# A change to a kernel

A Trainium2 kernel in raw Bass. Each change is traced through the code before it is run; then its result is given, and at the end why.

## The inputs

From the reference program:

~~~python
kernel_name = 'mk_flamingo_gated_d1_seqx_r4_8d9d30'
~~~

The reference program's inputs, by name, type and shape:

~~~text
x: float32 [2, 1024, 256]
ctx_1024: float32 [2, 77, 256]
mask_BxS_ff1: float32 [2, 1024]
mask_BxS2_ik0: int32 [2, 77]
g_xattn: float32 [1]
g_ffn: float32 [1]
L0_xattn_Ws: float32 [256, 256]
L0_xattn_W: float32 [256, 256]
L0_xattn_w: float32 [256, 1]
L0_xattn_b: float32 [1, 256]
L0_xattn_Wcw: float32 [1, 256]
L0_xattn_bcw: float32 [1]
L0_xattn_Wcb: float32 [1, 256]
L0_xattn_bcb: float32 [1]
L0_ffn_router_w: float32 [8, 256]
L0_ffn_w1: float32 [8, 1024, 256]
L0_ffn_w2: float32 [8, 256, 1024]
~~~

## The kernel

This version passes the check below. Parts that the changes do not touch are left out, as marked.

~~~python
from contextlib import ExitStack
import concourse.bass as bass
from concourse import mybir
ALU = mybir.AluOpType
ACT = mybir.ActivationFunctionType
AX = mybir.AxisListType
F32 = mybir.dt.float32
I32 = mybir.dt.int32
U32 = mybir.dt.uint32
P = 128
B, S, D, T = 2, 1024, 256, 77
E, H = 8, 1024
DC, HC = D // P, H // P
NTOK = B * S
QT = 512
NQ, TPQ = NTOK // QT, QT // P
CG = 4
RS = -(-T // CG)
TP = RS * CG
NBLK = RS * DC
HB = 4
# ... lines 22 to 24 left out
TABLES = (5, 6, 8)
BASE = (0, 5, 11, 19)
SURE = 19
def worst_case():
    lost = {0}
    for n, q, base in zip(TABLES, (1, 2, 3), BASE):
        after = set()
# ... lines 32 to 41 left out
    return SURE + max((2 * NTOK - P * SURE + w + E * (P - 1)) // P for w in lost)
NT = worst_case()
NT_LAST = NT - SURE
TABLES = TABLES + (NT_LAST,)
CAP = NTOK + P
PADROW = E * CAP
NROWS = PADROW + P
# ... lines 49 to 56 stand in the diff
    def __call__(self, ins, first=None):
        self.n += 1
# ... lines 59 to 65 stand in the diff
    with ExitStack() as ctx:
        def sb(name, shape, dt=F32):
            return ctx.enter_context(nc.sbuf_tensor(name, shape, dt))
        def sem(name):
            return ctx.enter_context(nc.semaphore(name))
        w1_st = sb("w1_st", [P, 2, DC, H])
        w2_sb = sb("w2_sb", [P, E, HC, D])
        featT = sb("featT", [P, DC, NQ, QT])
        hbuf = sb("hbuf", [P, HB, CG, QT])
        x_res = sb("x_res", [P, TPQ, D])
        text = sb("text", [P, DC * (D + B * TP)])
        rows = sb("rows", [P, TPQ, ROW])
        W_sb = sb("W_sb", [P, DC, D])
        sc = sb("sc", [P, TPQ, TP])
        tmp = sb("tmp", [P, 2, TPQ, TP])
        rhoT = tmp[:].rearrange("p a t c -> p (a t c)")[:, 0:QT]
        ident = sb("ident", [P, P])
        before = sb("before", [P, P])
        ones = sb("ones", [P, P])
        wpad = sb("wpad", [P, DC, 64])
        txtb = sb("txtb", [P, DC, B, TP])
        cwb = sb("cwb", [P, B, 2, TP])
        mneg = sb("mneg", [P, B, TP])
        cols = sb("cols", [P, 4, DC])
# ... lines 90 to 94 left out
        mv = sb("mv", [P, NTOK // P, 2])
        var = sb("var", [P, TPQ])
        rstd = sb("rstd", [P, NTOK // P])
# ... lines 98 to 128 left out
        full_i = sb("full_i", [P, E], I32)
# ... lines 130 to 144 left out
        tab_e = sb("tab_e", [P, NT], I32)
        tab_r = sb("tab_r", [P, NT], I32)
        tab_o = sb("tab_o", [P, NT, E])
        pad_r = sb("pad_r", [P, E], I32)
        pad = sb("pad", [P, ROW])
# ... lines 150 to 159 stand in the diff
        ctx_sb = text[:, DC * D:DC * (D + B * TP)].rearrange("p (c t) -> p c t", c=DC)
        wrep = x_res[:].rearrange("p t d -> p (t d)")[:, 0:2 * DC * P].rearrange("p (k c m) -> p k c m", k=2, c=DC)
        mask_i = sc[:, 0:B, :].bitcast(I32)
        xn = rows[:, :, 0:D]
        scratch = nc.dram_tensor("row_scratch", [NROWS, ROW], F32, kind="Internal").ap()
        def bank(name, n=1):
            return ctx.enter_context(nc.psum_tensor(name, [P, n * 512], F32))
        rho = [bank("rho0"), bank("rho1")]
        misc = [bank("misc0"), bank("misc1")]
        h_ps = bank("h_ps", 2)
        lg_bank = bank("lg_bank")
        y_bank = bank("y_bank")
# ... lines 172 to 177 stand in the diff
        fill_in = sem("fill_in")
        pads_in = sem("pads_in")
        pool_const = sem("pool_const")
# ... lines 181 to 183 left out
        setup_sb = sem("setup_sb")
# ... lines 185 to 191 left out
        xn_ok = sem("xn_ok")
        xnT_ps_ok = sem("xnT_ps_ok")
        xnT_sb_ok = sem("xnT_sb_ok")
        feat_ps_ok = sem("feat_ps_ok")
        feat_sb_ok = sem("feat_sb_ok")
        sum_ok = sem("sum_ok")
# ... lines 198 to 207 left out
        x1_out = sem("x1_out")
# ... lines 209 to 219 left out
        xs_in = [sem("xs_in" + str(n)) for n in range(4)]
        w1_in = [sem("w1_in0"), sem("w1_in1")]
        xsT_ok = sem("xsT_ok")
        h_ps_ok = sem("h_ps_ok")
        hg_ok = sem("hg_ok")
        meta_ok = sem("meta_ok")
        y_ps_ok = sem("y_ps_ok")
        y_ok = sem("y_ok")
        added = sem("added")
        N_CONST = 4
        POOL_CONSTS = 11
        DVE_CONSTS = 5
        x_rows = x.rearrange("b s d -> (b s) d").rearrange("(t p) d -> p t d", p=P)
        out_rows = out.rearrange("(t p) d -> p t d", p=P)
        PE_P = {13 * k + d: (k + 1, s) for k in range(NQ - 1)
                for d, s in ((1, "turn"), (4, "project0"), (6, "project1"), (7, "route"))}
        PE_P[0] = (0, "route")
        DVE_P = {13 * k + d: (k + 1, s) for k in range(NQ - 1)
                 for d, s in ((0, "stats"), (3, "norm"), (6, "turned"), (9, "projected0"), (11, "projected1"))}
        DVE_P[38] = (NQ - 1, "routed")
        PE_S = {4: "count"}
        ACT_S = [{}, {(1, 2): "exp", (3, 0): "tanh", (5, 2): "exp_router"},
                 {(2, 1): "exp", (4, 0): "tanh", (6, 1): "exp_router"},
# ... lines 243 to 254 stand in the diff
        for name, places in (("up0", UP), ("up1", tuple(u + 2 for u in UP)), ("down0", DOWN), ("down1", tuple(d + 2 for d in DOWN))):
            for i, g in enumerate(places):
                if g < LAST:
                    PE_TILE.setdefault(g, []).append((name, i))
        ACT_TILE = {g: i for i, g in enumerate(GELU) if g < LAST}
        DVE_TILE = {}
        for name, places in (("x", XOUT), ("y", YOUT)):
# ... lines 262 to 280 stand in the diff
            sp.dma_start(W_sb[:], W.rearrange("(c p) e -> p c e", p=P)).then_inc(W_in, 16)
            sp.dma_start(mask_i[:, :, 0:T], mask.partition_broadcast(P)).then_inc(consts_in, 16)
# ... lines 283 to 289 stand in the diff
            sp.wait_ge(pool_const, POOL_CONSTS)
            sp.dma_start(scratch[PADROW:NROWS, :], pad[:]).then_inc(fill_in, 16)
            def res_load(q):
                if q == 0:
                    sp.wait_ge(setup_ps, 4)
                else:
                    sp.wait_ge(x1_out, 16 * q)
                    sp.wait_ge(x2_ok, q)
                sp.dma_start(x_res[:], x_rows[:, TPQ * q:TPQ * (q + 1), :]).then_inc(xres_in, 16)
            def x1_store(q):
                sp.wait_ge(x1_ok, q + 1)
                sp.dma_start(out_rows[:, TPQ * q:TPQ * (q + 1), :], x_res[:]).then_inc(x1_out, 16)
            def pads(nth):
                sp.wait_ge(padrow_ok, nth + 1)
# ... lines 304 to 326 stand in the diff
                for i in tiles:
                    xs_load(i, i % 4)
            def weights_of(*tiles):
# ... lines 330 to 393 stand in the diff
            g.memset(negh[:], -0.5).then_inc(pool_const, 1)
            g.memset(ident[:], 0.0).then_inc(pool_const, 1)
            g.memset(ones[:], 1.0).then_inc(pool_const, 1)
            pool.wait_ge(pool_const, 3)
            g.affine_select(out=ident[:], in_=ident[:], compare_op=ALU.not_equal, fill=1.0, base=0,
                            pattern=[[-1, P]], channel_multiplier=1).then_inc(pool_const, 1)
            g.affine_select(out=before[:], in_=ones[:], compare_op=ALU.is_gt, fill=0.0, base=0,
                            pattern=[[1, P]], channel_multiplier=-1).then_inc(pool_const, 1)
            g.iota(tokid[:], pattern=[[P, NTOK // P]], base=0, channel_multiplier=1).then_inc(pool_const, 1)
            g.iota(iota8[:], pattern=[[1, E]], base=0, channel_multiplier=0,
                   allow_small_or_imprecise_dtypes=True).then_inc(pool_const, 1)
            g.iota(iotan[:], pattern=[[1, NT_LAST]], base=0, channel_multiplier=0,
                   allow_small_or_imprecise_dtypes=True).then_inc(pool_const, 1)
            g.memset(pad[:], 0.0).then_inc(pool_const, 1)
            g.iota(iota16[:], pattern=[[0, 2], [1, E]], base=0, channel_multiplier=0,
                   allow_small_or_imprecise_dtypes=True).then_inc(pool_const, 1)
            pool.wait_ge(pool_const, 9)
            g.iota(pad[:, D:D + 1].bitcast(I32), pattern=[[0, 1]], base=NTOK,
                   channel_multiplier=1).then_inc(pool_const, 1)
            pool.wait_ge(pool_const, POOL_CONSTS)
            pool.dma_start(out[NTOK:NTOK + P, :], pad[:, 0:D]).then_inc(added, 16)
            for q in range(NQ):
                pool.wait_ge(var1_ok, q + 1)
                g.tensor_tensor(rstd[:, TPQ * q:TPQ * (q + 1)], var[:], negh[:], ALU.pow).then_inc(rstd1_ok, 1)
# ... lines 418 to 420 left out
            def scatter(q):
                pool.wait_ge(pool_const, POOL_CONSTS)
                if q:
                    for i in range(BASE[q] - 4, BASE[q]):
                        pool.wait_ge(xs_in[i % 4], 80 * (i // 4 + 1))
                pool.wait_ge(rows_ok, q + 1)
                for t in range(TPQ):
                    for k in range(2):
# ... lines 429 to 474 stand in the diff
                if m:
                    h = hbuf[:, k % HB, 0:m, :]
                    ins = s.activation(h, h, ACT.Tanh)
                    if m == n:
                        ins.then_inc(h_ok, 1)
# ... lines 480 to 486 stand in the diff
                        ins.then_inc(h_ok, 1)
                    if (k, at) in ACT_S[q]:
                        settle(ACT_S[q][k, at], q - 1)
            def settle(step, q):
                if step == "exp":
                    act.wait_ge(shifted_ok, q + 1)
                    s.activation(sc[:], sc[:], ACT.Exp).then_inc(exp_ok, 1)
                elif step == "tanh":
                    act.wait_ge(ws_ok, q + 1)
                    s.activation(wt[:], ws[:], ACT.Tanh).then_inc(wt_ok, 1)
                elif step == "exp_router":
                    act.wait_ge(pick_ok, q + 1)
# ... lines 499 to 505 stand in the diff
                for k in range(NBLK):
                    tanh_block(q, k, q // 2)
                    if NBLK * q + k in ACT_TILE:
                        i = ACT_TILE[NBLK * q + k]
                        gelu(i, i % 2)
            gelu(13, 1)
            settle("exp", NQ - 1)
# ... lines 513 to 551 stand in the diff
                    e = int(step[-1])
                    pe.wait_ge(xnT_sb_ok, DC * (q + 1))
                    for c in range(DC):
                        ins = t.matmul(misc[e][:], W_sb[:, c, e * P:(e + 1) * P], xnT[:, c, :],
                                       start=(c == 0), stop=(c == DC - 1))
                    ins.then_inc(feat_ps_ok, 1)
            def route(q):
                pe.wait_ge(xnT_sb_ok, DC * (q + 1))
                for n in range(TPQ):
                    at = (TPQ * q + n) * E
                    for c in range(DC):
                        ins = t.matmul(lg_bank[:, at:at + E], xnT[:, c, n * P:(n + 1) * P], rT[:, c, :],
                                       start=(c == 0), stop=(c == DC - 1))
                ins.then_inc(route_ps_ok, 1)
            def rho_block(q, k):
                r, c = k // DC, k % DC
                pe.wait_ge(h_ok, NBLK * q + k + 1)
                n = CG if r < RS - 1 else T - CG * (RS - 1)
                for j in range(n):
                    last = r == RS - 1 or (r == RS - 2 and j >= T - CG * (RS - 1))
                    ins = t.matmul(rho[q % 2][32 * j:32 * j + 32, :], wpad[:, c, 31 - r:63 - r], hbuf[:, k % HB, j, :],
                                   start=(k == 0), stop=(last and c == DC - 1), skip_group_check=True)
                ins.then_inc(h_used, 1)
            def settle(step, q):
                if step == "turn_scores":
                    pe.wait_ge(rhoT_ok, q + 1)
                    for n in range(TPQ):
                        ins = t.transpose(misc[0][:, n * P:(n + 1) * P], rhoT[:, n * P:(n + 1) * P], ident[:])
                    ins.then_inc(rho_ps_ok, 1)
                elif step == "count":
                    pe.wait_ge(pick_ok, q + 1)
                    m = pick[:, 2].rearrange("p t e -> p (t e)")
                    t.matmul(misc[1][:, 0:TPQ * E], before[:], m, start=True, stop=True)
                    t.matmul(misc[1][:, TPQ * E:2 * TPQ * E], ones[:], m, start=True,
                             stop=True).then_inc(count_ps_ok, 1)
            def up(i, par, count, half):
# ... lines 588 to 594 stand in the diff
                        ins = t.matmul(h_ps[:, k * P:(k + 1) * P],
                                       w1_st[:, par, c, k * P:(k + 1) * P], xsT[:, par, :, c, :],
                                       start=(c == 0), stop=(c == DC - 1))
                if half == 1:
                    ins.then_inc(h_ps_ok, 1)
# ... lines 600 to 606 stand in the diff
                                   start=(c == 0), stop=(c == HC - 1))
# ... lines 608 to 614 stand in the diff
                    settle("turn_scores", q - 1)
                for k in range(NBLK):
                    todo = PE_TILE.get(NBLK * q + k, ())
# ... lines 618 to 623 left out
                    if q == 0 and k in PE_P:
                        if k == 0:
                            pe.wait_ge(consts_in, 16 * N_CONST)
                        if PE_P[k][1] == "route":
                            route(PE_P[k][0])
                        else:
                            prepare(PE_P[k][1], PE_P[k][0])
                    if q and k in PE_S:
                        settle(PE_S[k], q - 1)
                    for name, i in todo:
                        if name in ("up0", "up1"):
# ... lines 635 to 649 stand in the diff
            gate_projections()
            quarter(0)
            pe.wait_ge(feat_sb_ok, DC * NQ)
            pe.wait_ge(w_in, 16 * E)
            for q in range(1, NQ):
                quarter(q)
            e = expert(12)
# ... lines 657 to 671 stand in the diff
        @block.vector
        def _(dve):
            v = nc.vector
            loaded = (consts_in, 16 * N_CONST)
            v.memset(wpad[:], 0.0).then_inc(dve_const, 1)
            ctx4 = ctx_sb.rearrange("p c (b t) -> p (c b) t", b=B)
            v.memset(ctx4[:, :, T:TP], 0.0).then_inc(dve_const, 1)
            v.memset(mneg[:, :, T:TP], FILL).then_inc(dve_const, 1)
            def constants():
                dve.wait_ge(consts_in, 16 * N_CONST)
                dve.wait_ge(dve_const, 1)
                for c in range(DC):
                    v.tensor_copy(wpad[:, c, 31:32], cols[:, 0, c:c + 1])
                v.tensor_scalar(mneg[:, :, 0:T], mask_i[:, :, 0:T], 1.0, NEG, ALU.subtract,
                                ALU.mult).then_inc(dve_const, 1)
                dve.wait_ge(pool_const, POOL_CONSTS)
                for k in range(2):
                    for c in range(DC):
                        ins = v.tensor_scalar(wrep[:, k, c, :], ones[:], cols[:, 2 + k, c:c + 1], None, ALU.mult)
                ins.then_inc(dve_const, 1)
                v.tensor_scalar(region[:], iota8[:], float(CAP), None, ALU.mult)
# ... lines 693 to 713 stand in the diff
                        ins = v.bn_aggr(mv[:, TPQ * q + n, :], stats[:, n, :])
                    ins.then_inc(mv_ok, 1)
                    dve.wait_ge(mv_ok, q + 1)
                    v.tensor_scalar(var[:], mv[:, TPQ * q:TPQ * (q + 1), 1], EPS, None, ALU.add).then_inc(var1_ok, 1)
                elif step == "norm":
# ... lines 719 to 727 stand in the diff
                    v.tensor_copy(lg_n[:].rearrange("p t e -> p (t e)"), lg_bank[:, 0:NTOK // P * E]).then_inc(route_ok, 1)
                    dve.wait_ge(route_ok, 1)
# ... lines 730 to 742 stand in the diff
                    ins = v.tensor_scalar(hbuf[:, k % HB, j:j + 1, :], featT[:, c, q:q + 1, :],
                                          txtb[:, c, bb, CG * r + j:CG * r + j + 1], None, ALU.add)
                ins.then_inc(sum_ok, 1)
            link = Link(dve, s_link, 0)
            tlink = Link(dve, r_link, 0)
            def settle(step, q, bb):
                def wide(a, n, axis=2):
                    shape = list(a.shape)
                    shape.insert(axis, n)
                    return a.unsqueeze(axis).to_broadcast(shape)
                if step == "scores_out":
                    dve.wait_ge(h_used, NBLK * (q + 1))
                    v.tensor_copy(rhoT, rho[q % 2][:]).then_inc(rhoT_ok, 1)
                elif step == "mask":
                    dve.wait_ge(rho_ps_ok, q + 1)
                    scores = misc[0][:].rearrange("p (n j r) -> p n r j", n=TPQ, j=CG)[:, :, 0:RS, :]
                    m = wide(mneg[:, bb if isinstance(bb, int) else bass.ds(bb, 1), :].rearrange(
                        "p (r j) -> p r j" if isinstance(bb, int) else "p o (r j) -> p (o r) j", j=CG), TPQ, 1)
                    link(v.tensor_tensor(sc[:].rearrange("p n (r j) -> p n r j", j=CG), scores, m, ALU.add))
                    link(v.tensor_reduce(mx[:], sc[:], AX.X, ALU.max))
                    v.tensor_tensor(sc[:], sc[:], wide(mx[:], TP), ALU.subtract).then_inc(shifted_ok, 1)
# ... lines 764 to 775 left out
                elif step == "affine":
                    at = slice(TPQ * q, TPQ * (q + 1))
# ... lines 778 to 849 left out
            def ranks(q):
# ... lines 851 to 865 left out
                tlink(v.scalar_tensor_tensor(place_at[:, E:2 * E], shift[:], float(P), start[:], ALU.mult, ALU.add))
            def table(q):
                n, at = TABLES[q], BASE[q]
# ... lines 869 to 872 left out
                v.scalar_tensor_tensor(what[:, 0, 0:n, :], tile_no, float(P),
                                       place_at[:].unsqueeze(1).to_broadcast(whole), ALU.mult, ALU.add)
                tlink(v.tensor_tensor(owns[:, 0, 0:n, :], owns[:, 0, 0:n, :], owns[:, 1, 0:n, :], ALU.subtract))
                v.tensor_tensor(what[:, 0, 0:n, :], what[:, 0, 0:n, :], owns[:, 0, 0:n, :], ALU.mult)
                v.tensor_tensor(tab_o[:, at:at + n, :], owns[:, 0, 0:n, 0:E], owns[:, 0, 0:n, E:2 * E], ALU.add)
                tlink(v.tensor_tensor(what[:, 1, 0:n, :], owns[:, 0, 0:n, :],
                                      iota16[:].unsqueeze(1).to_broadcast(whole), ALU.mult))
                tlink(v.tensor_reduce(tabf[:, :, 0:n], what[:, :, 0:n, :], AX.X, ALU.add))
                v.tensor_scalar(tab_r[:, at:at + n], tabf[:, 0, 0:n], float(PADROW), None, ALU.add)
                v.tensor_copy(tab_e[:, at:at + n], tabf[:, 1, 0:n]).then_inc(table_ok, 1)
                if q < NQ - 1:
                    v.tensor_tensor(length[:], end[:], first[:], ALU.subtract)
                    tlink(v.tensor_scalar(taken[:], first[:], -1.0, float(n), ALU.mult, ALU.add))
                    tlink(v.scalar_tensor_tensor(taken[:], taken[:], 0.0, length[:], ALU.max, ALU.min))
# ... lines 887 to 911 stand in the diff
                        for step in DVE_S[k]:
# ... lines 913 to 976 stand in the diff
    from concourse.bass_utils import run_bass_kernel_spmd
    a = {k: np.ascontiguousarray(v) for k, v in inputs.items()}
    def column(v):
        return v.reshape(DC, P).T
    laid = {
        "x": a["x"],
        "ctxT": a["ctx_1024"].transpose(2, 0, 1).reshape(DC, P, B, T).transpose(1, 0, 2, 3).reshape(P, DC * B, T),
        "mask": a["mask_BxS2_ik0"],
        "columns": np.stack([column(a["L0_xattn_" + n]) for n in ("w", "b", "Wcw", "Wcb")], axis=1),
# ... lines 986 to 989 left out
        "w2": a["L0_ffn_w2"].transpose(2, 0, 1).reshape(HC, P, E, D).transpose(1, 2, 0, 3),
# ... lines 991 to 1001 left out
~~~

## The check

Each version is built for the chip and then run in the instruction-level simulator with its race detector on. The run must end, and the outputs must be finite and agree with the reference within bounds. A version can fail by a data race, a semaphore race, a deadlock, NaN or inf, wrong values, a read of memory that it has not written, or a refusal by the build. The simulator fills memory that was never written with NaN and refuses most reads of bytes that still belong to an earlier tile.

## Change 1, to the kernel above

~~~diff
--- before.py
+++ after.py
@@ -49,8 +49,6 @@
 META = 1 + E
 ROW = D + META
 P_LINKS = 1
-def in_register(eng, value):
-    return value if isinstance(value, int) else eng.to_reg(value)
 class Link:
     def __init__(self, eng, sem, base):
         self.eng, self.sem, self.base, self.n = eng, sem, base, 0
@@ -59,7 +57,6 @@
         ins.then_inc(self.sem, 1)
         value = self.base + self.n
         if first:
-            value = in_register(self.eng, value)
             self.eng.wait_ge(*first)
         self.eng.wait_ge(self.sem, value)
 def flamingo_moe(nc, x, ctxT, mask, columns, scalars, Ws, W, router, w1, w2, out):
@@ -150,10 +147,10 @@
         xs = sb("xs", [P, 4, 4, 2 * 32])
         xmeta = sb("xmeta", [P, 4, META])
         xsT = sb("xsT", [P, 2, 4, DC, 32])
-        meta = sb("meta", [P, 4, 2])
+        meta = sb("meta", [P, 8, 2])
         gates = sb("gates", [P, 2, E])
         hgT = sb("hgT", [P, 2, HC, P])
-        y_sb = sb("y_sb", [P, 2, D])
+        y_sb = sb("y_sb", [P, 4, D])
         xp = hgT[:, 1].rearrange("p c d -> p (c d)").rearrange("p (t d) -> p t d", t=TPQ)
         xnT = hgT[:, 0].rearrange("p c d -> p (c d)").rearrange("p (c k) -> p c k", c=DC)
         Ws_sb = text[:, 0:DC * D].rearrange("p (c d) -> p c d", c=DC)
@@ -172,6 +169,7 @@
         y_ps = y_bank[:, 0:D]
         consts_in = sem("consts_in")
         x_in = sem("x_in")
+        x0_in = [sem("x0_in0"), sem("x0_in1")]
         text_in = sem("text_in")
         W_in = sem("W_in")
         w_in = sem("w_in")
@@ -243,12 +241,11 @@
                  {(2, 1): "exp", (4, 0): "tanh", (6, 1): "exp_router"}]
         DVE_S = {3: ("scores_out",), 4: ("mask",), 5: ("gates",), 6: ("affine",), 7: ("scale", "top2", "x2"),
                  8: ("place",), 10: ("x1",), 12: ("ranks",), 14: ("table",)}
-        UP = (57, 65, 73, 81, 89, 101, 108, 115, 122, 129, 136, 143, 150, 157)
+        UP = (53, 60, 67, 74, 82, 100, 107, 114, 121, 128, 135, 142, 149, 156)
         EARLY = len(UP)
-        TURN = (54,) + tuple(u + 3 for u in UP[:4]) + (98,) + tuple(u + 3 for u in UP[5:])
-        DOWN = tuple(u + 4 for u in UP[1:5]) + (97,) + tuple(u + 4 for u in UP[6:] + (157,))
-        GELU = tuple(u + 6 - (u == 115) for u in UP)
-        XOUT = tuple(t + 4 for t in TURN)
+        DOWN = tuple(u + 4 for u in UP[1:5]) + (90,) + tuple(u + 4 for u in UP[6:])
+        GELU = tuple(u + 6 for u in UP)
+        XOUT = tuple(u + (2 if i in BASE else 0) for i, u in enumerate(UP)) + (157,)
         YOUT = tuple(d + 7 for d in DOWN)
         LAST = NQ * NBLK
         PE_TILE = {}
@@ -262,19 +259,17 @@
             for i, g in enumerate(places):
                 if g < LAST:
                     DVE_TILE.setdefault(g, []).append((name, i))
-        assert [sum(g < LAST for g in at) for at in (UP, DOWN, GELU, XOUT, YOUT)] == [14, 12, 13, 14, 11]
-        DIRECT0 = range(0, NBLK, 3)
+        assert [sum(g < LAST for g in at) for at in (UP, DOWN, GELU, XOUT, YOUT)] == [14, 12, 13, 15, 11]
+        DIRECT0 = range(2, NBLK, 6)
         def summed(q, k):
             n = CG if k // DC < RS - 1 else T - CG * (RS - 1)
             if q == 0:
-                return n, n - (1 if n == CG and k in DIRECT0 else 0)
+                return n, 0 if k < DC else n - (1 if n == CG and k in DIRECT0 else 0)
             return n, n - (3 if k < 6 else 1 if k < 14 else 0)
-        QUADS = (NT - 1 - (SURE + 1)) // 4
-        LOOP_END = SURE + 1 + 4 * QUADS
         block = ctx.enter_context(nc.Block())
         @block.sync
         def _(sp):
-            sp.dma_start(xp, x_rows[:, 0:TPQ, :]).then_inc(x_in, 16)
+            sp.dma_start(xp[:, 0:2], x_rows[:, 0:2, :]).then_inc(x0_in[0], 16)
             sp.dma_start(Ws_sb, Ws.rearrange("(c p) e -> p c e", p=P)).then_inc(text_in, 16)
             sp.dma_start(ctx_sb.rearrange("p c (b t) -> p (c b) t", b=B)[:, :, 0:T], ctxT).then_inc(text_in, 16)
             sp.dma_start(cols[:], columns).then_inc(consts_in, 16)
@@ -283,7 +278,7 @@
             sp.dma_start(gs[:], scalars.partition_broadcast(P)).then_inc(consts_in, 16)
             sp.dma_start(rT[:], router).then_inc(consts_in, 16)
             for q in range(1, NQ):
-                sp.wait_ge(xn_ok, q)
+                sp.wait_ge(xn_ok, TPQ * q)
                 sp.dma_start(xp, x_rows[:, TPQ * q:TPQ * (q + 1), :]).then_inc(x_in, 16)
             for e in range(E):
                 sp.dma_start(w2_sb[:, e], w2[:, e]).then_inc(w_in, 16)
@@ -304,23 +299,23 @@
                 for e in range(E):
                     r = sp.value_load(pad_r[0:1, e:e + 1], min_val=0, max_val=NROWS - P)
                     sp.dma_start(scratch[bass.ds(r, P), :], pad[:]).then_inc(pads_in, 16)
-            def settled(q):
+            def tabled(q):
                 sp.wait_ge(table_ok, q + 1)
+            def there(q):
                 sp.wait_ge(pads_in, 16 * E * (q + 1))
                 sp.wait_ge(scattered, 16 * 2 * TPQ * (q + 1))
-                sp.wait_ge(x1_out, 16 * (q + 1))
             def xs_load(i, slot4):
-                if not (isinstance(i, int) and i < 4):
-                    sp.wait_ge(meta_ok, 2 * i - 6)
-                r = sp.value_load(tab_r[0:1, bass.ds(i, 1)], min_val=0, max_val=NROWS - P)
+                if i >= 4:
+                    sp.wait_ge(meta_ok, 2 * (i - 4) + 2)
+                r = sp.value_load(tab_r[0:1, i:i + 1], min_val=0, max_val=NROWS - P)
                 src = scratch[bass.ds(r, P), 0:D].rearrange("(a j) (b k) -> b j a k", j=32, b=4)
                 for b in range(4):
                     sp.dma_start(xs[32 * b:32 * b + 32, slot4],
                                  src[b]).then_inc(xs_in[slot4], 16)
                 sp.dma_start(xmeta[:, slot4, :], scratch[bass.ds(r, P), D:ROW]).then_inc(xs_in[slot4], 16)
             def w1_load(i, par):
-                e = sp.value_load(tab_e[0:1, bass.ds(i, 1)], min_val=0, max_val=E - 1)
-                if not (isinstance(i, int) and i < 2):
+                e = sp.value_load(tab_e[0:1, i:i + 1], min_val=0, max_val=E - 1)
+                if i >= 2:
                     sp.wait_ge(hg_ok, i - 1)
                 sp.dma_start(w1_st[:, par], w1[:, bass.ds(e, 1)].rearrange("p o c m -> p (o c) m")).then_inc(w1_in[par], 16)
             def rows_of(*tiles):
@@ -330,64 +325,56 @@
                 for i in tiles:
                     w1_load(i, i % 2)
             res_load(0)
+            pads(0)
             x1_store(0)
+            tabled(0)
+            weights_of(0, 1)
+            sp.wait_ge(fill_in, 16)
+            there(0)
+            rows_of(0, 1, 2, 3)
             res_load(1)
-            pads(0)
-            sp.wait_ge(fill_in, 16)
-            settled(0)
-            rows_of(0)
-            weights_of(0)
-            rows_of(1)
-            weights_of(1)
-            rows_of(2, 3)
             weights_of(2)
             rows_of(4)
             weights_of(3, 4)
+            pads(1)
             x1_store(1)
+            tabled(1)
+            weights_of(5, 6)
+            there(1)
+            rows_of(5, 6, 7)
             res_load(2)
-            pads(1)
-            settled(1)
-            rows_of(5)
-            weights_of(5)
-            rows_of(6)
-            weights_of(6)
-            rows_of(7, 8)
+            rows_of(8)
             weights_of(7)
             rows_of(9)
             weights_of(8)
             rows_of(10)
             weights_of(9, 10)
+            pads(2)
             x1_store(2)
+            tabled(2)
+            weights_of(11)
+            there(2)
+            rows_of(11, 12, 13, 14)
+            weights_of(12)
             res_load(3)
-            pads(2)
-            settled(2)
-            rows_of(11)
-            weights_of(11)
-            rows_of(12)
-            weights_of(12)
-            rows_of(13)
+            rows_of(15)
             weights_of(13)
-            rows_of(14, 15)
+            rows_of(16)
             weights_of(14)
-            rows_of(16, 17)
-            weights_of(15)
-            rows_of(18)
-            weights_of(16, 17)
+            rows_of(17, 18)
+            weights_of(15, 16, 17)
             pads(3)
             weights_of(18)
             x1_store(3)
-            settled(3)
-            rows_of(SURE)
-            rows_of(SURE + 1)
-            weights_of(SURE)
-            with sp.Fori(0, QUADS) as n:
-                for u in range(1, 5):
-                    xs_load(SURE + 1 + u + 4 * n, (SURE + 1 + u) % 4)
-                    w1_load(SURE + u + 4 * n, (SURE + u) % 2)
-            for i in range(LOOP_END, NT):
-                if i < NT - 1:
-                    rows_of(i + 1)
+            tabled(3)
+            weights_of(19)
+            there(3)
+            rows_of(19, 20, 21)
+            for i in range(20, NT):
                 weights_of(i)
+                if i + 2 < NT:
+                    rows_of(i + 2)
+            sp.wait_ge(x1_out, 16 * NQ)
         @block.gpsimd
         def _(pool):
             g = nc.gpsimd
@@ -429,46 +416,49 @@
                         g.indirect_dma_start(
                             out=scratch, out_offset=bass.IndirectOffsetOnAxis(ap=slot[:, k, t:t + 1], axis=0),
                             in_=rows[:, t, :], in_offset=None).then_inc(scattered, 16)
-            def add(i, slot4):
-                y_count, add_count = in_register(pool, i + 1), in_register(pool, 16 * (i + 1))
-                pool.wait_ge(pool_const, POOL_CONSTS)
-                pool.wait_ge(y_ok, y_count)
-                pool.wait_ge(added, add_count)
+            def add(i):
+                if i in BASE:
+                    pool.wait_ge(x1_out, 16 * (BASE.index(i) + 1))
+                pool.wait_ge(y_ok, i + 1)
+                pool.wait_ge(added, 16 * (i + 1))
                 g.indirect_dma_start(
-                    out=out, out_offset=bass.IndirectOffsetOnAxis(ap=meta[:, slot4, 0:1].bitcast(I32), axis=0),
-                    in_=y_sb[:, slot4 % 2, :], in_offset=None, compute_op=ALU.add).then_inc(added, 16)
+                    out=out, out_offset=bass.IndirectOffsetOnAxis(ap=meta[:, i % 8, 0:1].bitcast(I32), axis=0),
+                    in_=y_sb[:, i % 4, :], in_offset=None, compute_op=ALU.add).then_inc(added, 16)
             root(0)
             scatter(0)
-            add(0, 0)
-            add(1, 1)
+            add(0)
+            add(1)
+            add(2)
             root(1)
             scatter(1)
-            for i in range(2, 6):
-                add(i, i % 4)
+            add(3)
+            add(4)
+            add(5)
+            add(6)
             root(2)
-            add(6, 2)
             scatter(2)
-            for i in range(7, 12):
-                add(i, i % 4)
+            for i in range(7, 13):
+                add(i)
             root(3)
-            add(12, 0)
-            add(13, 1)
+            add(13)
             scatter(3)
-            for i in range(14, SURE + 1):
-                add(i, i % 4)
-            with pool.Fori(0, QUADS) as n:
-                for u in range(1, 5):
-                    add(SURE + u + 4 * n, (SURE + u) % 4)
-            for i in range(LOOP_END, NT):
-                add(i, i % 4)
+            for i in range(14, NT):
+                add(i)
             pool.wait_ge(added, 16 * (NT + 1))
         @block.scalar
         def _(act):
             s = nc.scalar
+            act.dma_start(xp[:, 2:4], x_rows[:, 2:4, :]).then_inc(x0_in[1], 16)
             act.wait_ge(consts_in, 16 * N_CONST)
             s.activation(tg[:], gs[:, 0:2], ACT.Tanh).then_inc(gate_t, 1)
+            act.wait_ge(xnT_ps_ok, DC)
+            s.activation(xnT[:, 1, :], misc[1][:], ACT.Copy).then_inc(xnT_sb_ok, 1)
+            act.wait_ge(setup_sb, DC)
             def tanh_block(q, k, bb):
-                act.wait_ge(sum_ok, NBLK * q + k + 1)
+                if q == 0 and k < DC:
+                    act.wait_ge(feat_ps_ok, k + 1)
+                else:
+                    act.wait_ge(sum_ok, NBLK * q + k + 1 - DC)
                 n, m = summed(q, k)
                 r, c = k // DC, k % DC
                 at = 0
@@ -480,7 +470,7 @@
                     if (k, at) in ACT_S[q]:
                         settle(ACT_S[q][k, at], q - 1)
                 for j in range(m, n):
-                    ins = s.activation(hbuf[:, k % HB, j, :], featT[:, c, q, :],
+                    ins = s.activation(hbuf[:, k % HB, j, :], featT[:, c, q, :] if q or k >= DC else misc[c][:],
                                        ACT.Tanh, bias=txtb[:, c, bb, CG * r + j:CG * r + j + 1])
                     at += 1
                     if j == n - 1:
@@ -499,7 +489,7 @@
                     s.activation(dl[:], dl[:], ACT.Exp).then_inc(rexp_ok, 1)
             def gelu(i, par):
                 act.wait_ge(h_ps_ok, i + 1)
-                if not (isinstance(i, int) and i < 2):
+                if i >= 2:
                     act.wait_ge(y_ps_ok, i - 1)
                 s.activation(hgT[:, par].rearrange("p c k -> p (c k)"), h_ps[:], ACT.Gelu).then_inc(hg_ok, 1)
             for q in range(NQ):
@@ -513,39 +503,38 @@
             settle("tanh", NQ - 1)
             gelu(14, 0)
             settle("exp_router", NQ - 1)
-            for i in range(15, SURE + 1):
-                gelu(i, i % 2)
-            with act.Fori(0, QUADS) as n:
-                for u in range(1, 5):
-                    gelu(SURE + u + 4 * n, (SURE + u) % 2)
-            for i in range(LOOP_END, NT):
+            for i in range(15, NT):
                 gelu(i, i % 2)
         @block.tensor
         def _(pe):
             t = nc.tensor
+            pe.wait_ge(pool_const, 4)
+            for n in range(10):
+                t.matmul(rho[1][:, 0:P], ident[:], ident[:], start=True, stop=True)
             pe.wait_ge(text_in, 16 * 2)
             pe.wait_ge(dve_const, 2)
             for e in range(DC):
                 for c in range(DC):
-                    ins = t.matmul(misc[0][:, e * B * TP:(e + 1) * B * TP], Ws_sb[:, c, e * P:(e + 1) * P],
+                    ins = t.matmul(h_ps[:, e * B * TP:(e + 1) * B * TP], Ws_sb[:, c, e * P:(e + 1) * P],
                                    ctx_sb[:, c, :], start=(c == 0), stop=(c == DC - 1))
                 ins.then_inc(setup_ps, 1)
             def gate_projections():
                 pe.wait_ge(dve_const, DVE_CONSTS)
                 for k in range(2):
                     for c in range(DC):
-                        ins = t.matmul(h_ps[:, k * B * TP:(k + 1) * B * TP], wrep[:, k, c, :],
+                        ins = t.matmul(h_ps[:, 512 + k * B * TP:512 + (k + 1) * B * TP], wrep[:, k, c, :],
                                        ctx_sb[:, c, :], start=(c == 0), stop=(c == DC - 1))
                     ins.then_inc(setup_ps, 1)
             def prepare(step, q):
                 if step == "turn":
-                    pe.wait_ge(xn_ok, q + 1)
-                    for c in range(DC):
-                        if q:
-                            pe.wait_ge(feat_sb_ok, DC * (q - 1) + c + 1)
-                        for n in range(TPQ):
+                    for n in range(TPQ):
+                        pe.wait_ge(xn_ok, TPQ * q + n + 1)
+                        for c in range(DC):
+                            if q and n == 0:
+                                pe.wait_ge(feat_sb_ok, DC * (q - 1) + c + 1)
                             ins = t.transpose(misc[c][:, n * P:(n + 1) * P], xn[:, n, c * P:(c + 1) * P], ident[:])
-                        ins.then_inc(xnT_ps_ok, 1)
+                            if n == TPQ - 1:
+                                ins.then_inc(xnT_ps_ok, 1)
                 else:
                     if q == 0:
                         pe.wait_ge(W_in, 16)
@@ -588,7 +577,7 @@
                 if half == 0:
                     pe.wait_ge(w1_in[par], 16 * count)
                     pe.wait_ge(xsT_ok, i + 1)
-                    if not (isinstance(i, int) and i == 0):
+                    if i:
                         pe.wait_ge(hg_ok, i)
                 for k in range(HC // 2 * half, HC // 2 * (half + 1)):
                     for c in range(DC):
@@ -600,7 +589,7 @@
             def down(i, par, half, e):
                 if half == 0:
                     pe.wait_ge(hg_ok, i + 1)
-                    if not (isinstance(i, int) and i == 0):
+                    if i:
                         pe.wait_ge(y_ok, i)
                 for c in range(HC // 2 * half, HC // 2 * (half + 1)):
                     ins = t.matmul(y_ps, hgT[:, par, c, :], w2_sb[:, bass.ds(e, 1), c, :],
@@ -608,7 +597,7 @@
                 if half == 1:
                     ins.then_inc(y_ps_ok, 1)
             def expert(i):
-                return pe.value_load(tab_e[0:1, bass.ds(i, 1)], min_val=0, max_val=E - 1)
+                return pe.value_load(tab_e[0:1, i:i + 1], min_val=0, max_val=E - 1)
             def quarter(q):
                 e = None
                 if q:
@@ -635,15 +624,13 @@
                             up(i, i % 2, i // 2 + 1, int(name[-1]))
                         else:
                             down(i, i % 2, int(name[-1]), e)
-            def step(i, slot4, count, late=lambda: None):
-                par = slot4 % 2
+            def step(i, late=lambda: None):
                 e = expert(i - 1)
-                up(i, par, count, 0)
-                up(i, par, count, 1)
+                up(i, i % 2, i // 2 + 1, 0)
+                up(i, i % 2, i // 2 + 1, 1)
                 late()
-                down(i - 1, 1 - par, 0, e)
-                down(i - 1, 1 - par, 1, e)
-            pe.wait_ge(setup_sb, DC)
+                down(i - 1, (i - 1) % 2, 0, e)
+                down(i - 1, (i - 1) % 2, 1, e)
             prepare("turn", 0)
             prepare("project0", 0)
             prepare("project1", 0)
@@ -657,15 +644,10 @@
             down(12, 0, 0, e)
             settle("turn_scores", NQ - 1)
             down(12, 0, 1, e)
-            step(14, 2, 8)
-            step(15, 3, 8, late=lambda: settle("count", NQ - 1))
-            for i in range(16, SURE + 1):
-                step(i, i % 4, i // 2 + 1)
-            with pe.Fori(0, QUADS) as n:
-                for u in range(1, 5):
-                    step(SURE + u + 4 * n, (SURE + u) % 4, 2 * n + (SURE + u) // 2 + 1)
-            for i in range(LOOP_END, NT):
-                step(i, i % 4, i // 2 + 1)
+            step(14)
+            step(15, late=lambda: settle("count", NQ - 1))
+            for i in range(16, NT):
+                step(i)
             e = expert(NT - 1)
             down(NT - 1, (NT - 1) % 2, 0, e)
             down(NT - 1, (NT - 1) % 2, 1, e)
@@ -693,21 +675,26 @@
                 v.memset(cum[:, 0, :], 0.0)
                 v.memset(worked[:], 0.0)
                 v.memset(grain[:, 0:E], float(P))
+            def text_bias():
+                dve.wait_ge(consts_in, 16 * N_CONST)
                 dve.wait_ge(setup_ps, DC)
                 for e in range(DC):
                     v.tensor_scalar(txtb[:, e].rearrange("p b t -> p (b t)"),
-                                    misc[0][:, e * B * TP:(e + 1) * B * TP], cols[:, 1, e:e + 1], None,
+                                    h_ps[:, e * B * TP:(e + 1) * B * TP], cols[:, 1, e:e + 1], None,
                                     ALU.add).then_inc(setup_sb, 1)
             def gate_projections():
                 dve.wait_ge(setup_ps, DC + 2)
                 for k in range(2):
-                    v.tensor_copy(cwb[:, :, k, :], h_ps[:, k * B * TP:(k + 1) * B * TP]
+                    v.tensor_copy(cwb[:, :, k, :], h_ps[:, 512 + k * B * TP:512 + (k + 1) * B * TP]
                                   .rearrange("p (b t) -> p b t", b=B)).then_inc(setup_sb, 1)
             def prepare(step, q):
                 link = Link(dve, p_link, P_LINKS * q)
                 if step == "stats":
-                    dve.wait_ge(x_in, 16 * (q + 1))
+                    if q:
+                        dve.wait_ge(x_in, 16 * q)
                     for n in range(TPQ):
+                        if q == 0 and n % 2 == 0:
+                            dve.wait_ge(x0_in[n // 2], 16)
                         ins = v.bn_stats(stats[:, n, :], xp[:, n, :])
                     link(ins)
                     for n in range(TPQ):
@@ -719,9 +706,8 @@
                     dve.wait_ge(rstd1_ok, q + 1)
                     for n in range(TPQ):
                         m = TPQ * q + n
-                        ins = v.tensor_scalar(xn[:, n, :], xp[:, n, :], mv[:, m, 0:1], rstd[:, m:m + 1],
-                                              ALU.subtract, ALU.mult)
-                    ins.then_inc(xn_ok, 1)
+                        v.tensor_scalar(xn[:, n, :], xp[:, n, :], mv[:, m, 0:1], rstd[:, m:m + 1],
+                                              ALU.subtract, ALU.mult).then_inc(xn_ok, 1)
                     v.tensor_tensor(std[:, TPQ * q:TPQ * (q + 1)], var[:], rstd[:, TPQ * q:TPQ * (q + 1)], ALU.mult)
                 elif step == "routed":
                     dve.wait_ge(route_ps_ok, NQ)
@@ -730,13 +716,16 @@
                 elif step == "turned":
                     for c in range(DC):
                         dve.wait_ge(xnT_ps_ok, DC * q + c + 1)
-                        v.tensor_copy(xnT[:, c, :], misc[c][:]).then_inc(xnT_sb_ok, 1)
+                        if q or c == 0:
+                            v.tensor_copy(xnT[:, c, :], misc[c][:]).then_inc(xnT_sb_ok, 1)
                 else:
                     e = int(step[-1])
                     dve.wait_ge(feat_ps_ok, DC * q + e + 1)
                     v.tensor_copy(featT[:, e, q, :], misc[e][:]).then_inc(feat_sb_ok, 1)
             def sum_block(q, k, bb):
                 r, c = k // DC, k % DC
+                if q == 0 and k < DC:
+                    return
                 if NBLK * q + k >= HB:
                     dve.wait_ge(h_used, NBLK * q + k + 1 - HB)
                 for j in range(summed(q, k)[1]):
@@ -887,25 +876,24 @@
                     tlink(v.tensor_tensor(taken[:], taken[:], grain[:], ALU.mult))
                     tlink(v.tensor_tensor(worked[:], worked[:], taken[:, 0:E], ALU.add))
                     tlink(v.tensor_tensor(worked[:], worked[:], taken[:, E:2 * E], ALU.add))
-            def x_out(i, slot4, count):
-                dve.wait_ge(xs_in[slot4], 80 * count)
-                if not (isinstance(i, int) and i < 2):
+            def x_out(i):
+                dve.wait_ge(xs_in[i % 4], 80 * (i // 4 + 1))
+                if i >= 2:
                     dve.wait_ge(h_ps_ok, i - 1)
-                v.transpose(xsT[:, slot4 % 2].rearrange("p a c j -> p (a c j)"),
-                            xs[:, slot4].rearrange("p a k -> p (a k)")).then_inc(xsT_ok, 1)
-                if not (isinstance(i, int) and i < 4):
-                    dve.wait_ge(added, 16 * (i - 2))
-                v.tensor_copy(meta[:, slot4, 0:1], xmeta[:, slot4, 0:1])
-                v.tensor_tensor(gates[:, slot4 % 2], xmeta[:, slot4, 1:META],
-                                tab_o[:, bass.ds(i, 1), :].rearrange("p o e -> p (o e)"), ALU.mult).then_inc(meta_ok, 1)
+                v.transpose(xsT[:, i % 2].rearrange("p a c j -> p (a c j)"),
+                            xs[:, i % 4].rearrange("p a k -> p (a k)")).then_inc(xsT_ok, 1)
+                if i >= 8:
+                    dve.wait_ge(added, 16 * (i - 6))
+                v.tensor_copy(meta[:, i % 8, 0:1], xmeta[:, i % 4, 0:1])
+                v.tensor_tensor(gates[:, i % 2], xmeta[:, i % 4, 1:META], tab_o[:, i, :], ALU.mult).then_inc(meta_ok, 1)
                 dve.wait_ge(meta_ok, 2 * i + 1)
-                v.tensor_reduce(meta[:, slot4, 1:2], gates[:, slot4 % 2], AX.X, ALU.add).then_inc(meta_ok, 1)
-            def y_out(i, slot4):
+                v.tensor_reduce(meta[:, i % 8, 1:2], gates[:, i % 2], AX.X, ALU.add).then_inc(meta_ok, 1)
+            def y_out(i):
                 dve.wait_ge(y_ps_ok, i + 1)
                 dve.wait_ge(meta_ok, 2 * i + 2)
-                if not (isinstance(i, int) and i < 2):
-                    dve.wait_ge(added, 16 * i)
-                v.tensor_scalar(y_sb[:, slot4 % 2, :], y_ps, meta[:, slot4, 1:2], None, ALU.mult).then_inc(y_ok, 1)
+                if i >= 4:
+                    dve.wait_ge(added, 16 * (i - 2))
+                v.tensor_scalar(y_sb[:, i % 4, :], y_ps, meta[:, i % 8, 1:2], None, ALU.mult).then_inc(y_ok, 1)
             def quarter(q):
                 for k in range(NBLK):
                     if q and k in DVE_S:
@@ -913,64 +901,54 @@
                             settle(step, q - 1, (q - 1) // 2)
                     for name, i in DVE_TILE.get(NBLK * q + k, ()):
                         if name == "x":
-                            x_out(i, i % 4, i // 4 + 1)
+                            x_out(i)
                         else:
-                            y_out(i, i % 4)
+                            y_out(i)
                     sum_block(q, k, q // 2)
                     if q == 0:
-                        if k == 0:
-                            prepare("projected1", 0)
-                            dve.wait_ge(feat_sb_ok, DC)
                         if k == 4:
                             gate_projections()
                         if k in DVE_P:
                             prepare(DVE_P[k][1], DVE_P[k][0])
             prepare("stats", 0)
-            constants()
             prepare("norm", 0)
             prepare("turned", 0)
+            text_bias()
+            constants()
             prepare("projected0", 0)
+            prepare("projected1", 0)
             dve.wait_ge(setup_sb, DC)
-            dve.wait_ge(feat_sb_ok, 1)
+            dve.wait_ge(feat_sb_ok, DC)
             quarter(0)
             dve.wait_ge(feat_sb_ok, DC * NQ)
             for q in range(1, NQ):
                 quarter(q)
             settle("scores_out", 3, 1)
-            y_out(11, 3)
+            y_out(11)
+            x_out(15)
             settle("mask", 3, 1)
-            x_out(14, 2, 4)
+            y_out(12)
             settle("gates", 3, 1)
             settle("affine", 3, 1)
-            y_out(12, 0)
-            x_out(15, 3, 4)
+            x_out(16)
             settle("scale", 3, 1)
             settle("top2", 3, 1)
+            y_out(13)
             settle("x2", 3, 1)
-            y_out(13, 1)
             settle("place", 3, 1)
-            x_out(16, 0, 5)
+            y_out(14)
+            x_out(17)
             settle("x1", 3, 1)
             settle("ranks", 3, 1)
-            y_out(14, 2)
+            x_out(18)
+            y_out(15)
             settle("table", 3, 1)
-            x_out(17, 1, 5)
-            y_out(15, 3)
-            x_out(18, 2, 5)
-            y_out(16, 0)
-            x_out(19, 3, 5)
-            y_out(17, 1)
-            x_out(20, 0, 6)
-            y_out(18, 2)
-            with dve.Fori(0, QUADS) as n:
-                for u in range(1, 5):
-                    x_out(SURE + 1 + u + 4 * n, (SURE + 1 + u) % 4, n + (SURE + 1 + u) // 4 + 1)
-                    y_out(SURE - 1 + u + 4 * n, (SURE - 1 + u) % 4)
-            for i in range(LOOP_END, NT):
-                if i < NT - 1:
-                    x_out(i + 1, (i + 1) % 4, (i + 1) // 4 + 1)
-                y_out(i - 1, (i - 1) % 4)
-            y_out(NT - 1, (NT - 1) % 4)
+            y_out(16)
+            for i in range(19, NT):
+                x_out(i)
+                y_out(i - 2)
+            y_out(NT - 2)
+            y_out(NT - 1)
 def kernel(**inputs):
     import numpy as np
     import concourse.bacc as bacc
~~~

### Trace

1. Hunks in order.
- `in_register` is removed.
- `meta` grows to 8 slots, `y_sb` to 4; `x0_in` is new.
- `UP`, `DOWN`, `GELU`, `XOUT` and the assert are retimed; `summed` gives m = 0 for q = 0, k < DC.
- The first `xp` load is split: SP rows 0:2, ScalarE rows 2:4. `xn_ok` counts per tile.
- `settled` splits into `tabled` and `there`; the `x1_out` wait moves to `add`; all `Fori` loops unroll.
- ScalarE copies `misc[1]` to `xnT[:, 1]` and, for blocks 0 and 1, reads `misc[c]`.
- TensorE gains ten warm-up matmuls in `rho[1]`; text matmuls move to `h_ps[:, 0:320]`, gate projections to `h_ps[:, 512:832]`.
- VectorE: `text_bias` is split off, the prologue and tail are reordered.

2. Constants. DC = 2, RS = 20, TP = 80, NBLK = 40, LAST = 160, B·TP = 160. `UP`: 14 below 160. `DOWN` = 64, 71, 78, 86, 90, then 111, 118, 125, 132, 139, 146, 153, 160: 12 below. `GELU` ends 155, 162: 13. `XOUT` has 15 entries, last 157: 15. `YOUT` ends 153, 160, 167: 11 of 13. The assert holds.

3. Can the readers of `xp` meet an unloaded half? Stats for q = 0 wait `x0_in[n // 2]` at n = 0 and n = 2; each semaphore has one DMA. For q = 1, `x_in` ≥ 16 is the first increment now on it. The reload waits `xn_ok` ≥ 4, reached by the fourth `tensor_scalar` of norm 0. Every half is covered.

4. Turn 0. The loop is n outer, c inner; at n = 3 `xnT_ps_ok` becomes 1 after c = 0 and 2 after c = 1. VectorE waits 1 and copies `misc[0]` while TensorE may still write `misc[1]`, a different bank. ScalarE waits `xnT_ps_ok` ≥ 2 and copies `misc[1]`. `xnT_sb_ok` now has two incrementing engines; the printed waits are `DC * (q + 1)`, so 2 needs both copies. VectorE's next increment (turned 1) needs `xnT_ps_ok` ≥ 3, which TensorE gives only after passing that wait. No ambiguity arises.

5. `h_ps` banks. Text matmuls fill columns 0 to 319 (first bank); `text_bias` waits `setup_ps` ≥ 2 before reading. Gate projections fill 512 to 831 (second bank) after `dve_const` ≥ 5, which `constants()` now gives after `text_bias`. VectorE reads them after `setup_ps` ≥ 4. ScalarE's `txtb` bias is guarded by `act.wait_ge(setup_sb, DC)`. The warm-up reads `ident` after `pool_const` ≥ 4. The fourth increment in program order is the `affine_select` on `ident`, and later Pool instructions increment the same semaphore; this stays a lesser question. The lines giving the first two `text`-side waits are unchanged.

6. Do ScalarE and VectorE meet on `misc[0]`? `prepare("project0", 0)` on TensorE writes `misc[0][:]` and raises `feat_ps_ok` to 1; project1 writes `misc[1][:]` and raises it to 2.
- VectorE `projected0`: `dve.wait_ge(feat_ps_ok, DC * q + e + 1)` = 1, then `v.tensor_copy(featT[:, e, q, :], misc[e][:])`.
- ScalarE block (0, 0): `act.wait_ge(feat_ps_ok, k + 1)` = 1; `summed` gives n = 4, m = 0, so four activations read `misc[0][:]`.
Both are released by the same increment and read the whole bank on all 128 partitions. Before that ScalarE has waited only on `consts_in`, `xnT_ps_ok` and `setup_sb` ≥ 2, all earlier than VectorE's copy. VectorE waits on nothing from these ScalarE reads before its copy. Block (0, 1) and `projected1` repeat this on `misc[1]` at `feat_ps_ok` = 2. The Trainium skill, "PSUM — Partial Sum Buffer", states that two engines on one bank and quadrant at once raise a collision error, a ScalarE read against a VectorE read included. These pairs are unordered on every schedule.

7. Is the next write of `misc` ordered after ScalarE's reads? `PE_P[1]` = (1, "turn"). At k = 1 TensorE waits `xn_ok` ≥ 5 and `feat_sb_ok` ≥ 1, then ≥ 2; `feat_sb_ok` counts only VectorE's copies. The `rho_block` call in TensorE's `quarter` is in lines left out, so its place relative to the turn is not shown. A path through VectorE exists: norm 1 sits at `DVE_P[3]`, after `sum_block(0, 3)`, whose `h_used` wait applies only from index 4 (`>= HB`), so it is skipped. Apart from VectorE's own `link` and `mv_ok` counts, stats 1 and norm 1 wait on `x_in` and `rstd1_ok` only. That path therefore does not cover ScalarE. `rho_block(0, 0)` waits `h_ok` ≥ 1 and covers `misc[0]` if it precedes; `misc[1]` is covered only if `rho_block(0, 1)` also comes before the turn. This second conflict is possible, not shown.

8. `sum_ok`. Blocks 0 and 1 of q = 0 return early, so block index g gives count g − 1; ScalarE waits g + 1 − 2. For g = 2 that is 1, for g = 159 it is 158. With `DIRECT0` = 2, 8, …, m is 3 there, except at 38, where n and m are 1, so `ins` is bound. The counts agree. For g = 2 ScalarE reads `featT[:, 0, 0]` after `sum_ok` ≥ 1, which follows VectorE's `feat_sb_ok` ≥ 2 wait.

9. Slot reuse. `added` starts at 16 from the pad store, so add(j) done means 16(j + 2), and adds are serialised by `added` ≥ 16(i + 1). `meta` slot i % 8 was last read by add(i − 8): 16(i − 6), as written. `y_sb` slot i % 4 by add(i − 4): 16(i − 2), as written. `xs_load` waits `meta_ok` ≥ 2(i − 4) + 2, equal to the old 2i − 6.

10. `out` ordering. add(0), add(5), add(11), add(19) wait `x1_out` ≥ 16, 32, 48, 64; later adds follow on the same queue behind those waits. `res_load(1)` still waits `x1_out` ≥ 16 before the second store is issued, so one store is in flight at a time. SP ends on `x1_out` ≥ 64.

11. Cycles. SP's `weights_of(5, 6)` waits `hg_ok` ≥ 4 and ≥ 5, gelu(3) at 80 and gelu(4) at 88, which need only tiles 0 to 4, already loaded. x_out(5) at 102 follows. scatter(1) on Pool stands after add(2), needing y_out(2) at 85; x_out(5) is later. In the tail, scatter(3) needs add(13), hence y_out(13), placed before "place". y_out(16) needs `added` ≥ 224, add(12), which precedes root(3). No cycle appears in the printed lines. SBUF growth is about 2 KiB for `y_sb`; the total cannot be formed.

12. Weighing. The semaphore counts, slots and assert close. The fault met first is step 6: ScalarE's new reads of `misc[0]` and `misc[1]` against VectorE's copies from the same banks, unordered on every schedule and early in the run. The overwrite by turn 1 in step 7 ranks second. A refusal for registers from the unrolled `value_load` calls cannot be judged from the printed lines. The forecast is a PSUM bank conflict reported as a data race.

Verdict before the run: it fails with a data race (chance of passing: 22 in 100).

### Result

The version failed with a data race.

~~~text
PsumBankConflict: PSUM bank conflict (core 0): Activation READ(misc0) and the earlier DVE READ(misc0) both use PSUM bank 2, partitions 0-31, and nothing orders them: the earlier instruction is DVE instruction #32 and engine Activation is only synchronized with DVE instructions through #20.
Prior Instruction I-7928 : DVE TensorCopy wait:S[feat_ps_ok]>=1 out=[dt.float32@featT_set:[[4096, 128], [1, 512]]] in=[dt.float32@misc0_set:[[512, 128], [1, 512]]]  update:S[feat_sb_ok]++1
Current Instruction I-2920 : ACT Activation wait:S[feat_ps_ok]>=1 out=[dt.float32@hbuf_set:[[8192, 128], [1, 512]]] in=[dt.float32@misc0_set:[[512, 128], [1, 512]], dt.float32@txtb_set:[[320, 128], [1, 1]], 1, 0] func=ActivationFunctionType.Tanh 
~~~

## Trying a fix

Step 6 found this. DVE TensorCopy #32 is `projected0`, and the Activation is block 0 reading `misc[c][:]`; both wait only `feat_ps_ok` >= 1. ScalarE knows VectorE through #20. VectorE's copy should wait for `h_ok`, keeping the direct reads and closing step 7; the same wait at count 2 mends `misc[1]`.

~~~diff
--- before.py
+++ after.py
@@ -722,4 +722,6 @@
                     e = int(step[-1])
                     dve.wait_ge(feat_ps_ok, DC * q + e + 1)
+                    if q == 0:
+                        dve.wait_ge(h_ok, e + 1)
                     v.tensor_copy(featT[:, e, q, :], misc[e][:]).then_inc(feat_sb_ok, 1)
             def sum_block(q, k, bb):
~~~

`h_ok` reaches e + 1 with the last activation of block e, so each quarter-0 copy follows ScalarE's reads, and `feat_sb_ok` then covers them for turn 1. Blocks 0 and 1 need only `setup_sb` >= 2, `feat_ps_ok` and earlier counts, and `text_bias` precedes the copies, so no cycle appears. No memory is added. The remaining risk is a second fault hidden by this early one, in the retimed tiles, the unrolled tail or left-out lines. Chance of passing: 77 in 100.

The patched version passed the check.

The run confirms that the pair on `misc[0]` is ordered; the patched version was not run on a chip. The patch cures the fault and keeps ScalarE's direct reads of `misc`. It gives up the overlap of each of VectorE's quarter-0 copies with its own tanh block, so `quarter(0)` on VectorE also waits for those blocks. The pair on `misc[1]` is ordered by the same line at count 2, but no run tested it alone.

## Why change 1 failed

The deciding rule comes from the Trainium skill, "PSUM — Partial Sum Buffer": two engines may not use one bank and quadrant at once, read against read included. VectorE's copy also stands in the kernel before the change, where ScalarE's tanh blocks read `featT` and not `misc`. A chip would be harmed when the reads overlap: the same page states that a collision error is raised and colliding readers mostly get wrong data.

The trace in hindsight. The forecast before the first run was right, and step 6 decided it. Step 7 left its second conflict, turn 1 overwriting `misc` under ScalarE's tanh reads, resting on the left-out `rho_block` call. In the patched version `feat_sb_ok` follows those reads whatever the place of that call, so the conflict is closed. Step 11 could not form the SBUF total and step 12 could not judge the unrolled `value_load` calls; the build accepted both, since the run started. The patched version keeps the retimed counts, slots and the `pool_const` ≥ 4 wait of step 5, and the check accepted them.

To carry over. When a change lets a second engine read a matmul result directly from PSUM, list every other engine that reads or writes that bank and quadrant; two readers released by the same semaphore value, with nothing else that orders them, are unordered, and on PSUM a read against a read collides when the two overlap in time.
